# A change to a kernel

A Trainium2 kernel in raw Bass. Each change is traced through the code before it is run; then its result is given, and at the end why.

## The inputs

The reference program's inputs, by name, type and shape:

~~~text
L0_attn_a_x: float32 [16, 512, 128]
L0_attn_a_Wqk: float32 [128, 256]
L0_attn_a_bqk: float32 [256]
L0_attn_a_Wv: float32 [128, 128]
L0_attn_a_bv: float32 [128]
L0_attn_a_Wn: float32 [128, 16]
L0_attn_a_bn: float32 [16]
L0_attn_a_Wo: float32 [128, 128]
L0_attn_a_bo: float32 [128]
L0_attn_b_wq: float32 [128, 128]
L0_attn_b_bq: float32 [128]
L0_attn_b_wk: float32 [128, 128]
L0_attn_b_bk: float32 [128]
L0_attn_b_wv: float32 [128, 128]
L0_attn_b_bv: float32 [128]
L0_attn_b_wo: float32 [128, 128]
L0_attn_b_bo: float32 [128]
L0_ffn_router_w: float32 [128, 16]
L0_ffn_gate_w: float32 [16, 128, 128]
L0_ffn_up_w: float32 [16, 128, 128]
L0_ffn_down_w: float32 [16, 128, 128]
~~~

## The kernel

This version passes the check below. Parts that the changes do not touch are left out, as marked.

~~~python
from contextlib import ExitStack
import concourse.bass as bass
from concourse import mybir
F32 = mybir.dt.float32
BF16 = mybir.dt.bfloat16
I32 = mybir.dt.int32
U32 = mybir.dt.uint32
ALU = mybir.AluOpType
ACT = mybir.ActivationFunctionType
AX = mybir.AxisListType
P = 128
D = 128
H = 16
DH = D // H
GH = 4
NG = H // GH
E = 16
K = 2
B = 16
SEQ = 512
# ... lines 21 to 25 left out
UR = UT * P
SPAN = K * CAP + UR
GU = 2
GT = GU * UT
NX = 4
HALFB = B // 2
# ... lines 32 to 34 left out
UNITS = -(-(HALFB * SEQ * K // UR + E - 1) // (GU * NX)) * GU * NX
GRP = UNITS // GU
DUMMY = E * SPAN
UNSENT = DUMMY + UR
ZROW = UNITS * UR
MID = B // 2
TOPU = 6
QG = P // NG
# ... lines 43 to 53 left out
def build(nc, w, out):
    ctx = ExitStack()
    with ctx:
# ... lines 57 to 90 left out
        ident = sb("ident", [P, P])
        ones = sb("ones", [P, P])
        zeros = sb("zeros", [P, UT * D])
        onesb = sb("onesb", [P, P], BF16)
        before = sb("before", [P, P], BF16)
# ... lines 96 to 132 left out
        ohsum = sb("ohsum", [P, K * E], BF16)
# ... lines 134 to 170 left out
        tableA = sb("tableA", [1, 2 * UNITS], I32)
        tableB = sb("tableB", [1, 2 * UNITS], I32)
# ... lines 173 to 212 left out
        bank = [pb(f"bank{i}") for i in range(2)] + [pair[i // 2][:, i % 2, :] for i in range(2 * RING)]
        names = ("w_in w_in2 vm_zero consts1 consts2 consts3 headof_done qbias_done ms0 ms1 wnr x_in0 x_in1 bias_added " + " ".join(f"{k}_{n}" for k in ("att", "ffn") for n in "xn_ready tp_done xT_ready".split()) + " stats moments rs rstd_ready "
# ... lines 215 to 217 left out
                 "w_ready sent0 sent1 counts_done tb table_done tables zeroed stored_all "
# ... lines 219 to 264 left out
        def clear_tails(eng, seg, experts):
            eng.wait_ge(s["tables"], 2 * seg + 1)
# ... lines 267 to 274 left out
        def weights_of(eng, seg, g, count):
            at = g * GU + UNITS
            return nc.values_load_multi_w_load_instructions(
                table[seg % 2][0:1, at:at + count * GU], engines=[eng], min_val=0, max_val=E - 1)[1]
        @block.sync
        def _(sp):
            for h in range(2):
                sp.sem_inc(s[f"y_out{h}"], AHEAD)
            for dst, src in ((a_wq[:, :], w["a_Wqk"][:, 0:D]), (a_wk[:, :], w["a_Wqk"][:, D:2 * D]),
# ... lines 284 to 292 left out
                sp.dma_start(dst, src).then_inc(s["w_in"], 16)
# ... lines 294 to 300 left out
            for dst, src in ((f_w[:, :, 0:D], w["f_gate"].rearrange("e d h -> d e h")),
# ... lines 302 to 309 left out
                sp.dma_start(dst, src).then_inc(s["w_in2"], 16)
# ... lines 311 to 331 left out
            def ready(seg):
# ... lines 333 to 335 left out
                sp.wait_ge(s["tables"], 2 * (seg + 1))
# ... lines 337 to 347 left out
            def experts(seg):
                def store(g):
                    sp.wait_ge(s["y_ready"], g + 2 + seg * GRP)
                    at = g * GU * UR
                    sp.dma_start(ybuf[seg % 2][at:at + GU * UR, :].rearrange("(u p a) d -> p u (a d)", p=P, a=UT),
# ... lines 353 to 384 left out
        def _(pool):
            pool.memset(ident[:, :], 0.0)
            pool.memset(ones[:, :], 1.0)
            pool.memset(onesb[:, :], 1.0)
# ... lines 389 to 394 left out
            pool.memset(ohsum[:, :], 0.0)
# ... lines 396 to 402 left out
            pool.affine_select(out=ident[:, :], in_=ident[:, :], compare_op=ALU.not_equal, fill=1.0, base=0,
# ... lines 404 to 491 left out
            def copies(seg, g):
                at = seg * GRP + g
                if g == 0:
                    pool.wait_ge(s["tables"], 2 * (seg + 1))
                    pool.wait_ge(s["w_in2"], 16 * 11)
                if at >= NX:
                    pool.wait_ge(s["y_done"], at - NX + 1)
# ... lines 499 to 502 left out
            def masked_v(b, h, c, first=False):
# ... lines 504 to 508 left out
                src = toks[h][:, c, D:2 * D].rearrange("p (g j d) -> p j g d", g=NG, j=GH)
                pool.tensor_copy(dst, src).then_inc(s["vm_ready"], 1)
# ... lines 511 to 565 left out
            def normed(b, n, dst, kind, q, call):
# ... lines 567 to 569 left out
                at = slice(q * TB, q * TB + TB)
                pool.tensor_tensor(dst[:, :, :], xs[:, tiles_of(b), :], rstd[:, at].unsqueeze(2).to_broadcast([P, TB, D]),
                                   ALU.mult).then_inc(s[kind + "_scaled"], 1)
                pool.wait_ge(s[kind + "_scaled"], n - B + 1)
                pool.tensor_tensor(dst[:, :, :], dst[:, :, :], nmr[:, at].unsqueeze(2).to_broadcast([P, TB, D]),
# ... lines 575 to 646 left out
        def _(act):
# ... lines 648 to 652 left out
            def turned(n, kind, dst, src=bank[0]):
                act.wait_ge(s[kind + "_tp_done"], n + 1)
                act.activation(dst[:, :], src[:, :], ACT.Copy).then_inc(s[kind + "_xT_ready"], 1)
            def apply_norm(b, n, dst, kind, q, call):
# ... lines 657 to 659 left out
                for j in range(TB):
                    at = q * TB + j
                    last = act.activation(dst[:, j, :], xs[:, b * TB + j, :], ACT.Identity, bias=nmr[:, at:at + 1],
                                          scale=rstd[:, at:at + 1])
# ... lines 664 to 831 left out
        def _(dve):
# ... lines 833 to 861 left out
            def route_max(g, at):
                lg = at[:, 0:TB * E].rearrange("p (t e) -> p t e", e=E)
# ... lines 864 to 870 left out
                for j in range(TB):
                    last = dve.max(top8[:, j, :], lexp[:, j, :])
                last.then_inc(s["top_done"], 1)
                dve.tensor_reduce(lsum[:, :], lexp[:, :, :], AX.X, ALU.add).then_inc(s["lsum_done"], 1)
            def route_which(g):
                dve.wait_ge(s["top_done"], g + 1)
                for j in range(TB):
                    last = dve.max_index(top8i[:, j, :], top8[:, j, :], lexp[:, j, :])
                last.then_inc(s["topi_done"], 1)
            def route_choice(g):
                if g:
                    dve.wait_ge(s["w_ready"], g)
                dve.wait_ge(s["lsum_done"], g + 1)
                dve.reciprocal(linv[:, :], lsum[:, :]).then_inc(s["linv_done"], 1)
                dve.wait_ge(s["topi_done"], g + 1)
                dve.tensor_copy(topf[:, :, :], top8i[:, :, 0:K]).then_inc(s["topf_done"], 1)
                dve.wait_ge(s["linv_done"], g + 1)
                dve.tensor_tensor(topw[:, :, :], top8[:, :, 0:K], linv[:, :].unsqueeze(2).to_broadcast([P, TB, K]), ALU.mult)
            def route_hot(g):
                dve.wait_ge(s["topf_done"], g + 1)
                for k in range(K):
                    last = dve.tensor_tensor(oneh[:, :, k, :], eiota[:, :].unsqueeze(1).to_broadcast([P, TB, E]),
                                             topf[:, :, k:k + 1].to_broadcast([P, TB, E]), ALU.is_equal)
                last.then_inc(s["oneh_done"], 1)
            def route_counts(g):
                dve.wait_ge(s["oneh_done"], g + 1)
                dve.tensor_reduce(ohnew[:, :], oneh[:, :, :, :].rearrange("p t k e -> p (k e) t"), AX.X,
                                  ALU.add).then_inc(s["ohnew_done"], 1)
                dve.scalar_tensor_tensor(out=sbase[:, :, :], in0=topf[:, :, :], scalar=float(SPAN), in1=kbase[:, :, :],
                                         op0=ALU.mult, op1=ALU.add).then_inc(s["sbase_done"], 1)
                if second(g):
                    dve.tensor_tensor(leftoh[:, :, :].rearrange("p (t k) e -> p t k e", k=K), oneh[:, :, :, :],
                                      capleft[:, :, :].unsqueeze(1).to_broadcast([P, TB, K, E]), ALU.mult).then_inc(s["lefts"], 1)
                    dve.wait_ge(s["lefts"], 2 * nth_second(g) + 1)
                    dve.tensor_reduce(left[:, :, :].rearrange("p t k -> p (t k)"), leftoh[:, :, :], AX.X,
                                      ALU.add).then_inc(s["lefts"], 1)
            def route_top(g):
                route_best(g)
                route_which(g)
                route_choice(g)
                route_hot(g)
                route_counts(g)
            def route_ranks(g, at):
                dve.wait_ge(s["rank_done"], g + 1)
                dve.tensor_tensor(rkoh[:, :, :], at[:, P:2 * P].rearrange("p (t e) -> p t e", e=E),
                                  oneh[:, :, :, :].rearrange("p t k e -> p (t k) e"), ALU.mult).then_inc(s["rkoh_done"], 1)
                dve.wait_ge(s["ohnew_done"], g + 1)
                dve.tensor_tensor(ohsum[:, :], ohsum[:, :], ohnew[:, :], ALU.add).then_inc(s["ohsum_done"], 1)
                dve.wait_ge(s["rkoh_done"], g + 1)
                dve.tensor_reduce(rank[:, :, :].rearrange("p t k -> p (t k)"), rkoh[:, :, :], AX.X, ALU.add).then_inc(s["rk_done"], 1)
            dve.wait_ge(s["w_in"], 16 * 13)
            def scaled_q(b, h):
                dve.wait_ge(s["einv_ready"], b + 1)
                dve.wait_ge(s["q_done"], b + 1)
                dve.scalar_tensor_tensor(out=qTs[h][:, :], in0=bank[0][:, :], scalar=cols[:, 0:1], in1=einv[:, :],
                                         op0=ALU.add, op1=ALU.mult).then_inc(s["qT_ready"], 1)
            def k_and_v(b, h, half):
                dve.wait_ge(s["kv_done"], 2 * b + half + 1)
                dve.tensor_tensor(toks[h][:, 2 * half:2 * half + 2, :], bank[3][:, :].rearrange("p (t n) -> p t n", t=2),
                                  a_kvb[:, :].unsqueeze(1).to_broadcast([P, 2, 2 * D]), ALU.add).then_inc(s["tok_ready"], 1)
            def masked_scores(b, n, first):
                if not (first and n < NG):
                    dve.wait_ge(s["pv_done"], b * UA + 2 * n + 2 - 2 * NG)
                dve.wait_ge(s["sc_done"], b * UA + 2 * n + 2)
                dve.tensor_tensor(pTd[n % NG][:, :, :], pair[1 + n % 2][:, :, :].rearrange("p q (j t) -> p (q j) t", j=GH),
                                  causal[:, :].unsqueeze(1).to_broadcast([P, 2 * GH, P]), ALU.mult).then_inc(s["pT_ready"], 1)
            def masked_state(b, c):
                dve.wait_ge(s["state_done"], b * (TB - 1) + c + 1)
                dve.tensor_tensor(stm[c][:, :].rearrange("p (h d) -> p h d", h=H),
                                  bank[2][:, 0:D].rearrange("p (h d) -> p h d", h=H),
                                  headof[:, :].unsqueeze(2).to_broadcast([P, H, DH]), ALU.mult).then_inc(s["stm_ready"], 1)
            def residual_a(b):
                dve.wait_ge(s["bias_added"], b + 1)
                dve.wait_ge(s["o_done"], b + 1)
                xb = xs[:, tiles_of(b), :]
                dve.tensor_tensor(xb, xb, bank[0][:, :].rearrange("p (t d) -> p t d", t=TB), ALU.add).then_inc(s["x1_ready"], 1)
                dve.wait_ge(s["x1_ready"], b + 1)
            def attention_a(b, u, h, last=True, next=True, fetch=True, before=True):
                call = b + 2
                W = TB * (int(last) + int(fetch))
# ... lines 951 to 956 stand in the diff
                    route_counts(b - 3)
                for g in range(NG // 2):
                    masked_scores(b, NG // 2 + g, not last)
                if b >= 3:
# ... lines 961 to 970 stand in the diff
                    fresh = batch_stats(int(last), b + 2)
                    if not last:
                        fresh.then_inc(s["stats"], 1)
                for g in range(NG // 2):
                    masked_scores(b, NG + g, not last)
                masked_state(b, 1)
                if last:
                    residual_a(b - 1)
                    dve.wait_ge(s["moments"], call)
                    batch_stats(0, b - 1).then_inc(s["stats"], 1)
                if next:
                    scaled_q(b + 1, 1 - h)
                row_aggregates(call, W)
                masked_scores(b, 3 * NG // 2, not last)
                if next:
                    k_and_v(b + 1, 1 - h, 0)
                masked_scores(b, 3 * NG // 2 + 1, not last)
                masked_state(b, 2)
                if before:
                    route_best(b - 2)
# ... lines 991 to 998 stand in the diff
                    route_hot(b - 2)
                    route_counts(b - 2)
                    route_ranks(b - 2, bank[0])
                    route_max(b - 1, bank[0])
            links = [0]
            def link(ins):
                links[0] += 1
                ins.then_inc(s["tb"], 1)
                dve.wait_ge(s["tb"], links[0])
            def table_counts(seg, at):
                new = at[:, 0:K * E].rearrange("p (k e) -> p k e", k=K)
                dve.wait_ge(s["counts_done"], seg + 1)
                if seg % 2:
                    link(dve.tensor_tensor(cnt[:, :, :], new, capleft[:, :, :], ALU.min))
                else:
                    link(dve.tensor_scalar(cnt[:, :, :], new, float(CAP), None, ALU.min))
                dve.memset(ohsum[:, :], 0.0)
                dve.tensor_tensor(tailf[:, :], ebase[:, :], cnt[:, 1, :], ALU.add)
                link(dve.tensor_tensor(ntok[:, :], cnt[:, 0, :], cnt[:, 1, :], ALU.add))
                if seg % 2 == 0:
                    dve.tensor_scalar(capleft[:, :, :], cnt[:, :, :], -1.0, float(CAP), ALU.mult, ALU.add)
                link(dve.tensor_tensor(over[:, :, :], ntok[:, :].unsqueeze(2).to_broadcast([P, E, LNMAX]),
                                       mstep[:, :].unsqueeze(1).to_broadcast([P, E, LNMAX]), ALU.is_gt))
                dve.tensor_copy(tails[0:1, :], tailf[0:1, :]).then_inc(s["tables"], 1)
            def table_starts(seg):
                rowof = rowofs[seg % 2]
                tc = unitcol[:, 0:1].to_broadcast([P, E])
                link(dve.tensor_reduce(ntile[:, :], over[:, :, :], AX.X, ALU.add))
                link(dve.tensor_tensor_scan(tend[:, :], ones[:, 0:E], ntile[:, :], 0.0, ALU.mult, ALU.add))
                link(dve.tensor_tensor(tstart[:, :], tend[:, :], ntile[:, :], ALU.subtract))
                dve.tensor_tensor(past[:, :], tc, tend[:, :], ALU.is_ge)
                dve.tensor_tensor(reached[:, :], tc, tstart[:, :], ALU.is_ge)
                link(dve.scalar_tensor_tensor(out=rowof[:, :], in0=tstart[:, :], scalar=float(-UR), in1=ebase[:, :],
                                              op0=ALU.mult, op1=ALU.add))
            def table_rows(seg):
                rowof = rowofs[seg % 2]
                dve.tensor_tensor(here[:, :], reached[:, :], past[:, :], ALU.subtract)
                dve.tensor_reduce(texp[:, :], past[:, :], AX.X, ALU.add)
                link(dve.tensor_tensor(rowof[:, :], rowof[:, :], cnt[:, 0, :], ALU.subtract))
                dve.tensor_reduce(hsum[:, :], here[:, :], AX.X, ALU.add)
                dve.tensor_scalar(texpc[:, :], texp[:, :], float(E - 1), None, ALU.min)
                dve.tensor_scalar(tlin[:, :], unitcol[:, :], float(UR), float(-DUMMY), ALU.mult, ALU.add)
                link(dve.tensor_tensor(toff[:, :], here[:, :], rowof[:, :], ALU.mult))
                dve.tensor_reduce(toffs[:, :], toff[:, :], AX.X, ALU.add)
                link(dve.tensor_tensor(tlin2[:, :], tlin[:, :], hsum[:, :], ALU.mult))
                link(dve.scalar_tensor_tensor(out=trow[:, :], in0=tlin2[:, :], scalar=float(DUMMY), in1=toffs[:, :],
                                              op0=ALU.add, op1=ALU.add))
            def table_copy(seg, at):
                dve.wait_ge(s["table_done"], seg + 1)
                dve.tensor_copy(table[seg % 2][0:1, :], at[0:1, 0:2 * UNITS]).then_inc(s["tables"], 1)
            def table_slots(seg, part=range(3)):
                rowof = rowofs[seg % 2]
                cols = slice(FIRST[seg] * TB * K, LAST[seg] * TB * K)
                n = (LAST[seg] - FIRST[seg]) * TB * K
                if 0 in part:
                    dve.wait_ge(s["w_ready"], END[seg])
                    link(dve.tensor_tensor(whose[:, 0:n, :], expt[:, cols].unsqueeze(2).to_broadcast([P, n, E]),
                                           eiota[:, :].unsqueeze(1).to_broadcast([P, n, E]), ALU.is_equal))
                if 1 in part:
                    link(dve.tensor_tensor(whose[:, 0:n, :], whose[:, 0:n, :], rowof[:, :].unsqueeze(1).to_broadcast([P, n, E]),
                                           ALU.mult))
                if 2 in part:
                    dve.tensor_scalar(kept[:, cols], sent_at[:, cols], float(DUMMY), None, ALU.is_lt)
                    link(dve.tensor_reduce(shift[:, cols], whose[:, 0:n, :], AX.X, ALU.add))
                    link(dve.scalar_tensor_tensor(out=shift[:, cols], in0=sent_at[:, cols], scalar=float(-ZROW),
                                                  in1=shift[:, cols], op0=ALU.add, op1=ALU.subtract))
                    link(dve.tensor_tensor(shift[:, cols], shift[:, cols], kept[:, cols], ALU.mult))
                    link(dve.tensor_scalar(slots[:, cols], shift[:, cols], float(ZROW), None, ALU.add))
            dve.wait_ge(s["x_in0"], 16)
            norm(0, 0)
            scaled_q(0, 0)
            for half in range(2):
                k_and_v(0, 0, half)
            dve.wait_ge(s["x_in1"], 16)
            norm(1, 1)
            each_batch_b(dve, attention_a)
            def experts(seg, pieces=None):
                base, G = seg * GRP, GRP
                def hidden(g):
                    h = g % 2
# ... lines 1079 to 1111 left out
            def chain_a(g):
# ... lines 1113 to 1137 left out
                if g == 9:
                    table_counts(1, bank[1])
                if g == 10:
                    table_starts(1)
                    table_rows(1)
                if g == 11:
                    table_copy(1, bank[1])
# ... lines 1145 to 1220 left out
            def body(b, u, h, x, last=True, next=True, fetch=True, before=True):
                for n in range(PAIRS):
# ... lines 1223 to 1227 left out
                    if b == MID + 2 and n == 29:
                        table_counts(2, bank[0])
                    if b == MID + 3 and n == 1:
                        table_starts(2)
                    if b == MID + 3 and n == 2:
                        table_rows(2)
                    if b == MID + 3 and n == 30:
                        table_copy(2, bank[0])
# ... lines 1236 to 1285 left out
            def pieces(g):
# ... lines 1287 to 1321 left out
                if g == 17:
                    table_counts(3, bank[0])
                if g == 18:
                    table_starts(3)
                    table_rows(3)
                if g == 19:
                    table_copy(3, bank[0])
# ... lines 1329 to 1367 left out
        def _(pe):
            def turn(n, kind, src, dst=bank[0]):
                pe.wait_ge(s[kind + "_xn_ready"], n + 1)
                for j in range(TB):
                    last = pe.transpose(dst[:, j * P:(j + 1) * P], src[:, j, :], ident[:, :])
                last.then_inc(s[kind + "_tp_done"], 1)
            def logits(g, lg):
                pe.wait_ge(s["ffn_xT_ready"], g + 1)
                for j in range(TB):
                    last = pe.matmul(lg[:, j * E:(j + 1) * E], xfT[:, j * P:(j + 1) * P], rt_w[:, :], start=True, stop=True)
                last.then_inc(s["logits_done"], 1)
            def ranks(g, lg):
                pe.wait_ge(s["oneh_done"], g + 1)
                KE = K * E
                rk = lg[:, P:2 * P]
                pe.matmul(rk.rearrange("p (t n) -> p t n", n=KE), onesb[:, :],
                          ohsum[:, :].unsqueeze(1).to_broadcast([P, TB, KE]), start=True, stop=False)
                for j in range(TB - 1):
                    pe.matmul(lg[:, P + (j + 1) * KE:2 * P].rearrange("p (t n) -> p t n", n=KE), onesb[:, :],
                              oneh[:, j, :, :].rearrange("p k e -> p (k e)").unsqueeze(1).to_broadcast([P, TB - 1 - j, KE]),
                              start=False, stop=False)
                pe.matmul(rk, before[:, :], oneh[:, :, :, :].rearrange("p t k e -> p (t k e)"), start=False,
                          stop=True).then_inc(s["rank_done"], 1)
            pe.wait_ge(s["consts3"], 1)
            pe.wait_ge(s["wnr"], 1)
            pe.wait_ge(s["w_in"], 16 * 13)
            def project_n(b):
                pe.wait_ge(s["att_xT_ready"], b + 1)
                pe.matmul(bank[3][:, :], a_wnr[:, :], xnT[:, :], start=True, stop=True).then_inc(s["n_done"], 1)
            def project_q(b):
                pe.matmul(bank[0][:, :], a_wq[:, :], xnT[:, :], start=True, stop=True).then_inc(s["q_done"], 1)
            def project_k(b):
                pe.wait_ge(s["einv_ready"], b + 1)
                pe.matmul(bank[3][:, :], a_wk[:, :], xnT[:, :], start=True, stop=True).then_inc(s["k_done"], 1)
            def project_kv(b, half):
                if half:
                    pe.wait_ge(s["tok_ready"], 2 * b + 1)
                else:
                    pe.wait_ge(s["kT_ready"], b + 1)
                for j in range(2):
                    t = 2 * half + j
                    last = pe.matmul(bank[3][:, j * 2 * D:(j + 1) * 2 * D], xnT[:, t * P:(t + 1) * P], a_wkv[:, :],
                                     start=True, stop=True)
                last.then_inc(s["kv_done"], 1)
            def scores_a(b, h, c, first):
                for g in range(NG):
                    if g % 2 == 0 and not (first and c == 0):
                        pe.wait_ge(s["pT_ready"], (b * UA + NG * (c - 1) + g) // 2 + 1)
                    at = slice(QG * g, QG * (g + 1))
                    pe.matmul(bank[4 + g][:, :].rearrange("p (j t) -> p j t", j=GH), kTs[h][at, c * P:(c + 1) * P],
                              apart[h][at, :, c * P:(c + 1) * P], start=True, stop=True).then_inc(s["sc_done"], 1)
            def state(b, h, c):
                if c:
                    pe.wait_ge(s["stm_ready"], b * (TB - 1) + c)
                else:
                    pe.wait_ge(s["tok_ready"], 2 * b + 2)
                pe.matmul(bank[2][:, 0:D], toks[h][:, c, 0:D], toks[h][:, c, D:2 * D], start=(c == 0), stop=True,
                          skip_group_check=True).then_inc(s["state_done"], 1)
            def values(b, h, c):
                if c:
                    pe.wait_ge(s["stm_ready"], b * (TB - 1) + c)
                    pe.matmul(bank[1][:, c * P:(c + 1) * P], stm[c - 1][:, :], qTs[h][:, c * P:(c + 1) * P],
                              start=True, stop=False, skip_group_check=True)
                pe.wait_ge(s["pT_ready"], (b * UA + NG * (c + 1)) // 2)
                pe.wait_ge(s["vm_ready"], b * TB + c + 1)
                for j in range(GH):
                    for g in range(NG):
                        at = QG * g
                        last = pe.matmul(bank[1][at:at + QG, c * P:(c + 1) * P], vm[:, c, j * P + at:j * P + at + QG],
                                         pT[c % 2 * NG + g][:, j, :], start=(c == 0 and j == 0), stop=(j == GH - 1),
                                         skip_group_check=True)
                        if j == GH - 1:
                            last.then_inc(s["pv_done"], 1)
            def out_a(b):
                pe.wait_ge(s["ctxT_ready"], b + 1)
                for j in range(TB):
                    last = pe.matmul(bank[0][:, j * D:(j + 1) * D], ctxT[:, j * P:(j + 1) * P], a_wo[:, :], start=True, stop=True)
                last.then_inc(s["o_done"], 1)
            def attention_a(b, u, h, last=True, next=True, fetch=True, before=True):
                pe.wait_ge(s["kT_ready"], b + 1)
                pe.wait_ge(s["turns_ready"], b + 1)
                scores_a(b, h, 0, not last)
                if last:
                    values(b - 1, 1 - h, TB - 1)
                state(b, h, 0)
                if before:
                    pe.wait_ge(s["qT_ready"], b + 1)
                    turn(b - 2, "ffn", xnf[(b - 2) % NF])
                if next:
                    turn(b + 1, "att", xna, bank[3])
                scores_a(b, h, 1, not last)
                if before:
                    logits(b - 2, bank[0])
                if b >= 3:
                    ranks(b - 3, bank[0])
                if last:
                    pe.wait_ge(s["ctxT_ready"], b)
                values(b, h, 0)
                if next:
                    project_n(b + 1)
                scores_a(b, h, 2, not last)
                state(b, h, 1)
                if last:
                    if before:
# ... lines 1472 to 1483 stand in the diff
                    project_k(b + 1)
                    if last:
                        pe.wait_ge(s["x1_ready"], b)
                    project_q(b + 1)
                scores_a(b, h, 3, not last)
                state(b, h, 2)
# ... lines 1490 to 1495 stand in the diff
                    pe.wait_ge(s["x1_ready"], b)
                    turn(b - 1, "ffn", xnf[(b - 1) % NF])
                    logits(b - 1, bank[0])
# ... lines 1499 to 1509 stand in the diff
            project_q(0)
            project_k(0)
            for half in range(2):
                project_kv(0, half)
            each_batch_b(pe, attention_a)
            values(B - 1, 1, TB - 1)
            def experts(seg, pieces=None):
                base, G = seg * GRP, GRP
                if seg == 0:
                    pe.wait_ge(s["w_in2"], 16 * 11)
                def turn_x(g):
                    r = g % NX
                    pe.wait_ge(s[f"xe_in{r}"], ((base + g) // NX + 1) * 16 * GU)
                    pe.wait_ge(s["xeT_ready"], g + base)
                    for j in range(GT):
                        last = pe.transpose(bank[2][:, j * P:(j + 1) * P], xe[seg % 2][r][:, j, :], ident[:, :])
                    last.then_inc(s["xe_tp"], 1)
                def gate_up(g):
                    h, r = g % 2, g % NX
                    pe.wait_ge(s["xeT_ready"], g + 1 + base)
                    pe.wait_ge(s["unit_w_ready"], NX * seg + min(g, NX - 1) + 1)
                    if g >= NX:
                        pe.wait_ge(s["unit_w_act"], seg * (GRP - NX) + g - NX + 1)
                    for k in range(2):
                        for u in range(GU):
                            last = pe.matmul(bank[3 + 2 * h + k][:, u * UR:(u + 1) * UR], unit_w[r][:, u, k * D:(k + 1) * D],
                                             xeT[h][:, UT * u:UT * (u + 1), :].rearrange("p j n -> p (j n)"),
                                             start=True, stop=True)
                    last.then_inc(s["gu_done"], 1)
                def down(g):
                    h, r = g % 2, g % NX
                    pe.wait_ge(s["hid_done"], g + 1 + base)
                    pe.wait_ge(s["y_ready"], g + base + 1)
                    for j in range(GT):
                        last = pe.matmul(bank[7][:, j * D:(j + 1) * D], hid[h][:, j, :], unit_w[r][:, j // UT, 2 * D:3 * D],
                                         start=True, stop=True)
                    last.then_inc(s["y_done"], 1)
                turn_x(0)
                for g in range(G):
                    if g + 1 < G:
                        turn_x(g + 1)
                    gate_up(g)
                    if g:
                        down(g - 1)
                    if pieces:
                        pieces(g)
                down(G - 1)
            def chain_a(g):
                b = B - 1
                if g == 0:
                    pe.wait_ge(s["lsub_done"], b)
                    pe.wait_ge(s["rk_done"], b)
                    out_a(b)
                if g == 2:
                    pe.wait_ge(s["x1_ready"], B)
                    ranks(b - 1, bank[0])
                if g == 4:
                    pe.wait_ge(s["rk_done"], B)
                    turn(b, "ffn", xnf[b % NF])
                if g == 5:
                    logits(b, bank[0])
                if g == 8:
                    pe.wait_ge(s["lsub_done"], B)
                    ranks(b, bank[0])
                if g == 9:
                    counts(1, bank[1])
                if g == 11:
                    table_rows(1, bank[1])
            experts(0, chain_a)
            def project_q(n):
                pe.wait_ge(s["att_xT_ready"], n + B + 1)
                pe.matmul(bank[0][:, :], b_wq[:, :], xnT[:, :], start=True, stop=True).then_inc(s["bproj_done"], 1)
            def project_k(n):
                pe.wait_ge(s["qm_ready"], n + 1)
                pe.matmul(bank[0][:, :], b_wk[:, :], xnT[:, :], start=True, stop=True).then_inc(s["bproj_done"], 1)
            def scores(b, h, n, first):
                t, j, a = n // (H // 2), n % (H // 2) // 2, n % 2
                for q in range(2):
                    if n >= RING:
                        pe.wait_ge(s["bmax_done"], 2 * (b * PAIRS + n - RING) + q + 1)
                    elif not first:
                        pe.wait_ge(s["bmax_done"], 2 * (b * PAIRS - (PAIRS - 1 - n) % RING) + q - 1)
                    at = slice(QG * (2 * a + q), QG * (2 * a + q + 1))
                    pe.matmul(pair[n % RING][:, q, :], apart[h][at, j, t * P:(t + 1) * P], kTs[h][at, HALF:],
                              start=True, stop=True).then_inc(s["bsc_done"], 1)
            def turn_largest(b, h):
                pe.wait_ge(s["bmax_done"], 2 * (b * PAIRS + PAIRS))
                for t in range(TB):
                    last = pe.transpose(bank[0][0:H, t * P:(t + 1) * P], smax[h][:, t, :], ident[:, :])
# ... lines 1599 to 1615 left out
            def turn_exp(b):
                pe.wait_ge(s["aexp_done"], b + 1)
                for t in range(TB):
                    last = pe.transpose(bank[1][:, t * P:(t + 1) * P], aexp[:, t * P:(t + 1) * P], ident[:, :])
# ... lines 1620 to 1637 left out
            def body(b, u, h, x, last=True, next=True, fetch=True, before=True):
                pe.wait_ge(s["bkT_ready"], b + 1)
                pe.wait_ge(s["kdiff_done"], b + 1)
                for n in range(PAIRS):
                    scores(b, h, n, not last)
                    if b >= 3 and n == 3:
                        pe.wait_ge(s["lsub_done"], b + B - 2)
                        if b == MID + 3:
                            pe.wait_ge(s["tables"], 5)
                        if b == MID + 4:
                            pe.wait_ge(s["tables"], 6)
# ... lines 1649 to 1687 left out
                    if b in (MID + 2, MID + 3) and n == 30:
                        pe.wait_ge(s["lsub_done"], b + B - 1)
                        if b == MID + 2:
                            counts(2, bank[0])
                        else:
                            table_rows(2, bank[0])
# ... lines 1694 to 1708 left out
            def pieces(g):
# ... lines 1710 to 1748 left out
                if g == 17:
                    pe.wait_ge(s["rk_done"], 2 * B + 1)
                    counts(3, bank[0])
                if g == 19:
                    table_rows(3, bank[0])
# ... lines 1754 to 1762 left out
def kernel(**inputs):
# ... lines 1764 to 1766 left out
    arrays = {n: np.ascontiguousarray(inputs[src]) for n, src in _NAMES.items()}
    for n, src in _TURNED.items():
        arrays[n] = np.ascontiguousarray(np.asarray(inputs[src]).T)
# ... lines 1770 to 1776 left out
~~~

## The check

Each version is built for the chip and then run in the instruction-level simulator with its race detector on. The run must end, and the outputs must be finite and agree with the reference within bounds. A version can fail by a data race, a semaphore race, a deadlock, NaN or inf, wrong values, a read of memory that it has not written, or a refusal by the build. The simulator fills memory that was never written with NaN and refuses most reads of bytes that still belong to an earlier tile.

## Change 1, to the kernel above

~~~diff
--- before.py
+++ after.py
@@ -951,6 +951,10 @@
                 for g in range(NG // 2):
                     masked_scores(b, g, not last)
                 masked_state(b, 0)
+                if b == MID + 3:
+                    table_counts(0, bank[2][:, P:2 * P])
+                if b == MID + 6:
+                    table_copy(0, bank[2][:, P:2 * P])
                 if b >= 3:
                     route_choice(b - 3)
                     route_hot(b - 3)
@@ -961,10 +965,6 @@
                     route_ranks(b - 3, bank[0])
                 if before:
                     route_max(b - 2, bank[0])
-                if b == MID + 2:
-                    table_counts(0, bank[0])
-                if b == MID + 3:
-                    table_copy(0, bank[0])
                 if fetch:
                     dve.wait_ge(s[f"x_in{h}"], 16 * (u + 2))
                     dve.wait_ge(s["moments"], call)
@@ -991,8 +991,9 @@
                     route_which(b - 2)
                 if next:
                     k_and_v(b + 1, 1 - h, 1)
-                if b == MID + 2:
+                if b == MID + 3:
                     table_starts(0)
+                if b == MID + 4:
                     table_rows(0)
                 if not next:
                     route_choice(b - 2)
@@ -1472,12 +1473,6 @@
                         pe.wait_ge(s["lsub_done"], b - 1)
                     if b >= 3:
                         pe.wait_ge(s["rk_done"], b - 1)
-                    if b == MID + 2:
-                        counts(0, bank[0])
-                        pe.wait_ge(s["tables"], 1)
-                    if b == MID + 3:
-                        table_rows(0, bank[0])
-                        pe.wait_ge(s["tables"], 2)
                     out_a(b - 1)
                 values(b, h, 1)
                 if next:
@@ -1490,6 +1485,11 @@
                 if next:
                     project_kv(b + 1, 0)
                 values(b, h, 2)
+                if b == MID + 2:
+                    counts(0, bank[2][:, P:2 * P])
+                if b == MID + 5:
+                    pe.wait_ge(s["tables"], 1)
+                    table_rows(0, bank[2][:, P:2 * P])
                 if next:
                     project_kv(b + 1, 1)
                 else:
@@ -1499,11 +1499,13 @@
                     ranks(b - 2, bank[0])
             def counts(seg, at):
                 pe.wait_ge(s["ohsum_done"], END[seg])
-                pe.matmul(at[:, 0:K * E], onesb[:, :], ohsum[:, :], start=True, stop=True).then_inc(s["counts_done"], 1)
+                pe.matmul(at[:, 0:K * E], onesb[:, :], ohsum[:, :], start=True, stop=True,
+                          skip_group_check=True).then_inc(s["counts_done"], 1)
             def table_rows(seg, at):
                 pe.wait_ge(s["tb"], (11, 22, 45, 62)[seg])
                 for n, src in enumerate((trow, texpc)):
-                    last = pe.matmul(at[0:1, n * UNITS:(n + 1) * UNITS], src[:, 0:1], ident[:, 0:UNITS], start=True, stop=True)
+                    last = pe.matmul(at[0:1, n * UNITS:(n + 1) * UNITS], src[:, 0:1], ident[:, 0:UNITS], start=True, stop=True,
+                                     skip_group_check=True)
                 last.then_inc(s["table_done"], 1)
             turn(0, "att", xna, bank[3])
             project_n(0)
~~~

### Trace

1. Hunks in diff order.
   - DVE `attention_a`, after `masked_state(b, 0)`: `table_counts(0, ...)` at b == MID+3 = 11 and `table_copy(0, ...)` at b == MID+6 = 14, both reading `bank[2][:, P:2 * P]`.
   - DVE: the old calls on bank[0] at b = 10 and 11 are removed.
   - DVE, late in the batch: `table_starts(0)` at b = 11, `table_rows(0)` at b = 12. Both were at 10.
   - PE, before `out_a`: `counts`, `table_rows` and the waits `tables` 1 and 2 are removed.
   - PE, after `values(b, h, 2)`: `counts(0, bank[2][:, P:2 * P])` at b = 10; at b = 13, wait `tables` 1, then `table_rows(0, ...)`.
   - `counts` and PE `table_rows` gain `skip_group_check=True`.

2. Chain of semaphores. At b = 10 DVE runs `route_ranks(7)`, which takes `ohsum_done` to 8. `counts` waits for `END[0]`, whose line is left out; the old call sat at the same batch, so 8 fits. DVE at b = 11 waits `counts_done` 1, already issued by PE at b = 10. The `tb` count for segment 0 is: counts 3 links (cnt, ntok, over), starts 4, rows 4, total 11, which matches `(11, 22, 45, 62)[0]`. PE waits for 11 at b = 13 and DVE reaches 11 at b = 12. `table_copy` waits `table_done` 1 at b = 14, after PE at 13. No cycle appears.

3. Is `ohsum` zeroed before `ranks(8)` reads it? PE at b = 11 runs `ranks(b - 3)` = `ranks(8)`, which waits `oneh_done` 9. That comes from `route_hot(8)`, which DVE issues at b = 11 after `table_counts(0)` and its `dve.memset(ohsum[:, :], 0.0)`. The memset is followed by links that DVE waits on before `route_hot`. `route_ranks(8)` also adds to `ohsum` later in the same batch. `capleft` is written before `route_counts(8)` as well. The `oneh_done` wait covers the PE read.

4. Do written-bits damage anything? State accumulates in `bank[2][:, 0:D]` with `start=(c == 0)` for c = 0, 1, 2. `counts` with `start=True` clears the bits of the whole bank, as the Trainium skill's PSUM page states, but it is issued after `state(b, h, 2)`, and the next state is `state(11, h, 0)` with start. No accumulation is open between, and a clear leaves data alone, so the state sum in columns 0:128 and the counts in 128:160 both survive. The same holds for the rows at b = 13.

5. Is the DVE read at b = 11 ordered against PE's next write of bank 2? After `state(11, 0)`, PE's next write there is `state(11, h, 1)`, waiting `stm_ready` 3·11+1 = 34, which `masked_state(11, 0)` gives before `table_counts`. That wait alone is too early. However, `scores_a(b, h, 2)` stands before `state(b, h, 1)` and waits `pT_ready` (16·11 + 4·1 + 0)//2 + 1 = 91 (UA taken as NG·TB = 16). Count 91 = 8·11+3 is `masked_scores` n = 2, which DVE issues after `table_counts`, whose links force completion of the bank read. Ordered. `table_copy` at b = 14 stands in the same place before n = 2 on DVE's in-order queue, and the same `scores_a` wait covers it.

6. Is PE's write by `counts` at b = 10 ordered after DVE's last read of bank 2? That read is `masked_state(10, 2)`:
   `bank[2][:, 0:D].rearrange(...)`, then `.then_inc(s["stm_ready"], 1)`, bringing `stm_ready` to 3·10+3 = 33.
   PE sequence: `state(10, h, 2)`, `project_kv(11, 0)`, `values(10, h, 2)`, `counts`. Besides `project_kv(11, 0)`'s wait for `kT_ready` 12, the waits are:
   - `state(10, h, 2)`: `stm_ready` 32, meaning `masked_state(10, 1)`.
   - `values(10, h, 2)`: `stm_ready` 32 again; `pT_ready` (160+12)//2 = 86 = 8·10+6, meaning n = 5; `vm_ready` 43 from Pool.
   - `counts`: `ohsum_done` 8, reached mid-batch on DVE.
   None asks for 33. The wait for 33 is in `values(10, ..., 3)`, issued at b = 11 after `scores_a`, so it follows `counts`.

7. Could an earlier wait imply it indirectly? DVE reaches `masked_state(10, 2)` only after n = 6, `k_and_v(11, ·, 0)` and n = 7. `k_and_v(11, ·, 0)` waits `kv_done` 23, which `project_kv(11, 0)` gives immediately before `values(10, h, 2)`. So an ordering could come only from a wait after that matmul: those in `values` and `counts`. `stm_ready` and `pT_ready` are met earlier on DVE, and `ohsum_done` 8 also. `vm_ready` 43 is Pool's copy of `toks[h]` chunk 2 of batch 10; the waits inside `masked_v` are left out, and nothing printed links that copy to the state read. The two streams run side by side: PE does 17 matmuls then `counts`, while DVE does `k_and_v`, a 1024-column product and the state read.

8. Does it matter that columns differ (0:128 read, 128:160 written)? The PSUM page says a TensorE write and a VectorE read of one bank and quadrant collide even on disjoint columns, and that guarding must be by bank and quadrant. Both accesses span all 128 partitions. The kernel elsewhere waits by bank: `project_kv` half 1 waits `tok_ready` before writing other columns of bank 3.

9. `table_rows(0, ...)` at b = 13 sits in the same place: it writes `at[0:1, ...]`, partition 0, bank 2, while `masked_state(13, 2)` (to `stm_ready` 42) may read. `tables` 1 and `tb` 11 are met at b = 11 and 12, so they do not order it. This is a second instance, on quadrant 0.

10. Remaining places. Widths: `counts` uses 32 columns. Rows use 2·UNITS; `UT`'s line is left out, but bank 2 holding GT·P columns in `turn_x` suggests UT = 2, UNITS = 48, so 96 of 128. Removed wait `tables` 2 guarded `out_a` overwriting bank[0]; the tables no longer sit there, so it has no use. Outside consumers of `tables` wait by count and only see it later.

11. Weighing: values and termination hold up in the trace. The unordered pair is PE `counts` at b = 10 against DVE `masked_state(10, 2)` in bank 2, first met there and again at b = 13. The forecast is a data race reported as a PSUM bank conflict; the remaining doubt is whether the detector counts disjoint columns of one bank.

Verdict before the run: it fails with a data race (chance of passing: 20 in 100).

### Result

The version failed with a data race.

~~~text
PsumBankConflict: PSUM bank conflict (core 0): PE WRITE(pair0) and the earlier DVE READ(pair0) both use PSUM bank 0, partitions 0-31, and nothing orders them: the earlier instruction is DVE instruction #522 and engine PE is only synchronized with DVE instructions through #505.
Prior Instruction I-14474 : DVE TensorTensor wait:S[state_done]>=33 out=[dt.float32@stm2_set:[[128, 128], [1, 128]]] in=[dt.float32@pair0_set:[[1024, 128], [1, 128]], dt.float32@headof_set:[[16, 128], [1, 16], [0, 8]]] op=AluOpType.mult  update:S[stm_ready]++1
Current Instruction I-21156 :  PE Matmult wait:S[ohsum_done]>=8 out=[dt.float32@pair0_set+128:[[1024, 128], [1, 32]]] in=[dt.bfloat16@ohsum_set:[[32, 128], [1, 32]], dt.bfloat16@onesb_set:[[128, 128], [1, 128]]] start_tensor_calc=True stop_tensor_calc=True tile_size=(128, 128) tile_position=(0, 0)  update:S[counts_done]++1
~~~

## Trying a fix

Steps 6, 7 and 9 found it: DVE #522 is `masked_state(10, 2)` (`state_done` 33), PE is synchronized only through #505, and `counts` waits only for `ohsum_done` 8. A repair needs `stm_ready` 33 before `counts` and 42 before `table_rows`.

~~~diff
--- before.py
+++ after.py
@@ -1487,7 +1487,9 @@
                 values(b, h, 2)
                 if b == MID + 2:
+                    pe.wait_ge(s["stm_ready"], (b + 1) * (TB - 1))
                     counts(0, bank[2][:, P:2 * P])
                 if b == MID + 5:
                     pe.wait_ge(s["tables"], 1)
+                    pe.wait_ge(s["stm_ready"], (b + 1) * (TB - 1))
                     table_rows(0, bank[2][:, P:2 * P])
                 if next:
~~~

Counts 33 and 42 are given by the last `masked_state` of each batch, so both writes follow the read. DVE needs only `project_kv(b + 1, 0)`, `scores_a` 3, `values` 1 and `state` 2 to get there, all issued before the new waits, so no cycle appears. The next increment follows `state(b + 1, h, 0)`, after the wait. The remaining risk is a hidden conflict around the later table reads or a left-out user of the tables; it seems small. Chance of passing: 88 in 100.

The patched version passed the check.

The pass confirms both writes of the tables' path ordered behind the state reads; the patched version was not run on a chip, and neither new wait was tested alone. The patch cures the fault. It gives up the overlap of `masked_state` 2 with `project_kv(b + 1, 1)` in batches 10 and 13. The forecast's "DVE needs only" is false: `scaled_q(b + 1, 1 - h)` also waits for `q_done` and `einv_ready`, and `residual_a` for `o_done`. PE issues `project_q(b + 1)` and `out_a(b - 1)` before the new waits as well, but the lines that give `einv_ready`, `bias_added` and `moments` are left out, so that no cycle runs through them rests on the pass.

## Why change 1 failed

The deciding rule is the Trainium skill's PSUM page's: two engines on one bank and quadrant need ordering even at disjoint columns. Before the change the calls wrote `bank[0]`, behind the `lsub_done` and `rk_done` waits before `out_a`, so they never met the state read. The page measures wrong reads and a `PSUM_COLLISION` error, so on a chip the state read could return wrong data, with that error, when the two overlap in time (not run).

The trace in hindsight. Step 6 decided it: "None asks for 33". Step 8 is false in "before writing other columns of bank 3": `project_kv` uses `j * 2 * D` for both halves, so half 1 rewrites the same columns 0:512, and that line shows nothing about disjoint columns.

The message settles step 8's question about columns, the left-out `vm_ready` path in step 7, and `END[0]` as 8, assumed in step 2. Step 10's UT = 2 is inferred from `turn_x`, because the line that sets `UT` is left out; 48 units follows from it.

The message names only the pair of batch 10. Step 9's second instance, `masked_state(13, 2)` against `table_rows`, is read from the code, and no run reported it. The patched version orders it by the wait for 42.

To carry over. When a matmul is moved into spare columns of a PSUM bank, find each other engine's last access, read or write, to any columns in that bank and quadrant, and check that a wait PE meets before the matmul counts that access or something ordered after it, not only the access before it.
